# Hand-synchronised five-engine pipeline for a macaron block: MoE FFN, linear attention, MoE FFN over 16 token groups

A Trainium2 kernel in raw Bass, reviewed for correctness before it was run.

## The reference

~~~python
import numpy as np
import jax
import jax.numpy as jnp
def _softmax(x, axis=-1):
    return jax.nn.softmax(x, axis=axis)
def _gelu(x):
    return jax.nn.gelu(x, approximate=True)
def _silu(x):
    return jax.nn.silu(x)
def _sigmoid(x):
    return jax.nn.sigmoid(x)
def _layernorm(x, axis=-1, eps=1e-05):
    m = jnp.mean(x, axis=axis, keepdims=True)
    v = jnp.var(x, axis=axis, keepdims=True)
    return (x - m) / jnp.sqrt(v + eps)
def _scatter_add(tgt, idx, src, axis=0):
    return tgt.at[idx].add(src)
def _segment_sum(src, seg, n):
    return jax.ops.segment_sum(src, seg, n)
kernel_name = 'mk_macaron_d1_jaxref_r8_930874'
def setup_inputs(seed: int=0):
    np.random.seed(seed)
    _w = jnp.asarray
    def _L0_attn_setup():
        import jax, jax.numpy as jnp
        import numpy as np
        DIM = 128
        HEADS = 16
        HEAD_DIM = DIM // HEADS
        ROPE_BASE = 500000.0
        SCALE = HEAD_DIM ** (-0.5)
        def _rope_cos_sin(T, dtype=jnp.float32):
            inv_freq = 1.0 / ROPE_BASE ** (jnp.arange(0, HEAD_DIM, 2, dtype=jnp.float32) / HEAD_DIM)
            t = jnp.arange(T, dtype=jnp.float32)
            freqs = t[:, None] * inv_freq[None, :]
            emb = jnp.concatenate([freqs, freqs], axis=-1)
            return (jnp.cos(emb).astype(dtype), jnp.sin(emb).astype(dtype))
        def _rotate_half(x):
            x1, x2 = jnp.split(x, 2, axis=-1)
            return jnp.concatenate([-x2, x1], axis=-1)
        def _apply_rope(x, cos, sin):
            return x * cos + _rotate_half(x) * sin
        key = jax.random.key(seed)
        k1, k2, k3 = jax.random.split(key, 3)
        B, T = (4, 512)
        x = jax.random.normal(k1, (B, T, DIM), dtype=jnp.float32)
        W_qkv = jax.random.normal(k2, (DIM, 3 * DIM), dtype=jnp.float32) * DIM ** (-0.5)
        W_out = jax.random.normal(k3, (DIM, DIM), dtype=jnp.float32) * DIM ** (-0.5)
        return {'x': x, 'W_qkv': W_qkv, 'W_out': W_out}
    _L0_attn_in = _L0_attn_setup()
    def _L0_ffn_setup():
        import jax, jax.numpy as jnp
        import numpy as np
        N_EMBD = 128
        EXPERT_SIZES = [(4, 128), (4, 256)]
        TOP_K = 2
        B, S = (1, 256)
        WIDTHS = []
        for count, size in EXPERT_SIZES:
            WIDTHS += [size] * count
        OFFSETS = np.concatenate([[0], np.cumsum(WIDTHS)]).astype(np.int64)
        E = len(WIDTHS)
        TOTAL_W = int(OFFSETS[-1])
        MAX_W = max(WIDTHS)
        def _stack_experts(w1, w2):
            W1e, W2e = ([], [])
            for e in range(E):
                off, wd = (int(OFFSETS[e]), WIDTHS[e])
                pad = MAX_W - wd
                W1e.append(jnp.pad(w1[:, off:off + wd], ((0, 0), (0, pad))))
                W2e.append(jnp.pad(w2[off:off + wd, :], ((0, pad), (0, 0))))
            return (jnp.stack(W1e), jnp.stack(W2e))
        key = jax.random.key(seed)
        k1, k2, k3, k4 = jax.random.split(key, 4)
        x = jax.random.normal(k1, (B, S, N_EMBD), jnp.float32)
        router_w = jax.random.normal(k2, (E, N_EMBD), jnp.float32) * 0.02
        w1 = jax.random.truncated_normal(k3, -3.0, 3.0, (N_EMBD, TOTAL_W), jnp.float32) * 0.02
        w2 = jax.random.truncated_normal(k4, -3.0, 3.0, (TOTAL_W, N_EMBD), jnp.float32) * 0.02
        return {'x': x, 'router_w': router_w, 'w1': w1, 'w2': w2}
    _L0_ffn_in = _L0_ffn_setup()
    _d = {'L0_attn_x': _L0_attn_in['x'], 'L0_attn_W_qkv': _L0_attn_in['W_qkv'], 'L0_attn_W_out': _L0_attn_in['W_out'], 'L0_ffn_router_w': _L0_ffn_in['router_w'], 'L0_ffn_w1': _L0_ffn_in['w1'], 'L0_ffn_w2': _L0_ffn_in['w2']}
    _x0 = _d['L0_attn_x']
    _d['L0_attn_x'] = jax.random.normal(jax.random.fold_in(jax.random.key(seed), 1), (32, 256, 128), dtype=_x0.dtype)
    del _x0
    return _d
def reference(L0_attn_x, L0_attn_W_qkv, L0_attn_W_out, L0_ffn_router_w, L0_ffn_w1, L0_ffn_w2):
    def _L0_attn_ref(x, W_qkv, W_out):
        import jax, jax.numpy as jnp
        import numpy as np
        DIM = 128
        HEADS = 16
        HEAD_DIM = DIM // HEADS
        ROPE_BASE = 500000.0
        SCALE = HEAD_DIM ** (-0.5)
        def _rope_cos_sin(T, dtype=jnp.float32):
            inv_freq = 1.0 / ROPE_BASE ** (jnp.arange(0, HEAD_DIM, 2, dtype=jnp.float32) / HEAD_DIM)
            t = jnp.arange(T, dtype=jnp.float32)
            freqs = t[:, None] * inv_freq[None, :]
            emb = jnp.concatenate([freqs, freqs], axis=-1)
            return (jnp.cos(emb).astype(dtype), jnp.sin(emb).astype(dtype))
        def _rotate_half(x):
            x1, x2 = jnp.split(x, 2, axis=-1)
            return jnp.concatenate([-x2, x1], axis=-1)
        def _apply_rope(x, cos, sin):
            return x * cos + _rotate_half(x) * sin
        B, T, D = x.shape
        H, hd = (HEADS, HEAD_DIM)
        qkv = (x @ W_qkv).reshape(B, T, 3, H, hd).transpose(2, 0, 3, 1, 4)
        q, k, v = (qkv[0], qkv[1], qkv[2])
        cos, sin = _rope_cos_sin(T, q.dtype)
        q = _apply_rope(q, cos, sin)
        k = _apply_rope(k, cos, sin)
        q_feat = jax.nn.elu(q * SCALE) + 1.0
        k_feat = jax.nn.elu(k) + 1.0
        kv = jnp.einsum('bhtd,bhtv->bhdv', k_feat, v)
        k_sum = k_feat.sum(axis=2)
        denom = jnp.maximum(jnp.einsum('bhtd,bhd->bht', q_feat, k_sum), 1e-06)
        out = jnp.einsum('bhtd,bhdv->bhtv', q_feat, kv) / denom[..., None]
        out = out.transpose(0, 2, 1, 3).reshape(B, T, D)
        return out @ W_out
    def _L0_ffn_ref(x, router_w, w1, w2):
        import jax, jax.numpy as jnp
        import numpy as np
        N_EMBD = 128
        EXPERT_SIZES = [(4, 128), (4, 256)]
        TOP_K = 2
        B, S = (1, 256)
        WIDTHS = []
        for count, size in EXPERT_SIZES:
            WIDTHS += [size] * count
        OFFSETS = np.concatenate([[0], np.cumsum(WIDTHS)]).astype(np.int64)
        E = len(WIDTHS)
        TOTAL_W = int(OFFSETS[-1])
        MAX_W = max(WIDTHS)
        def _stack_experts(w1, w2):
            W1e, W2e = ([], [])
            for e in range(E):
                off, wd = (int(OFFSETS[e]), WIDTHS[e])
                pad = MAX_W - wd
                W1e.append(jnp.pad(w1[:, off:off + wd], ((0, 0), (0, pad))))
                W2e.append(jnp.pad(w2[off:off + wd, :], ((0, pad), (0, 0))))
            return (jnp.stack(W1e), jnp.stack(W2e))
        b, s, d = x.shape
        xf = x.reshape(-1, d)
        logits = xf @ router_w.T
        probs = jax.nn.sigmoid(logits.astype(jnp.float32))
        topw, sel = jax.lax.top_k(probs, TOP_K)
        topw = topw / (topw.sum(-1, keepdims=True) + 1e-20)
        topw = topw.astype(x.dtype)
        onehot = sel[:, :, None] == jnp.arange(E)[None, None, :]
        combine = jnp.sum(topw[:, :, None] * onehot, axis=1)
        W1e, W2e = _stack_experts(w1, w2)
        h = jnp.einsum('td,edw->tew', xf, W1e)
        h = jnp.square(jax.nn.relu(h))
        y = jnp.einsum('tew,ewd->ted', h, W2e)
        out = jnp.einsum('ted,te->td', y, combine)
        return out.reshape(b, s, d)
    x = L0_attn_x
    x = x + 0.5 * _L0_ffn_ref(_layernorm(x, axis=-1), L0_ffn_router_w, L0_ffn_w1, L0_ffn_w2)
    x = x + _L0_attn_ref(_layernorm(x, axis=-1), L0_attn_W_qkv, L0_attn_W_out)
    x = x + 0.5 * _L0_ffn_ref(_layernorm(x, axis=-1), L0_ffn_router_w, L0_ffn_w1, L0_ffn_w2)
    return x
_drawn_inputs = setup_inputs
def setup_inputs(seed=0):
    import zlib
    import numpy as np
    out = dict(_drawn_inputs(seed))
    spreads = {}
    factors = {'L0_ffn_router_w': 5.616, 'L0_ffn_w1': 5.345, 'L0_ffn_w2': 4.917}
    for name, (base, spread) in spreads.items():
        noise = np.random.default_rng([zlib.crc32(name.encode()), seed]).standard_normal(out[name].shape)
        drawn = base * np.exp(spread * noise) if base else spread * noise
        out[name] = jnp.asarray(drawn.astype(out[name].dtype))
    for name, factor in factors.items():
        out[name] = (out[name] * factor).astype(out[name].dtype)
    return out
~~~

## The kernel

A first version; none has passed the check yet.

The kernel runs the whole macaron layer with `x` resident in SBUF, streaming 16 groups of 512 tokens through three streams, `f1`, `at` and `f2`, with the second FFN seven groups behind the first. Every compute engine executes one static `iteration(t, par)` schedule, and explicit semaphores count completed groups. The up and QKV projections use hi/lo float32r splits to keep near-fp32 accuracy. Top-2 routing is computed by pairwise ranking, and expert sums and layer-norm scalars go to GpSimd. `runs()` turns iterations with the same set of live stages into hardware loops.

~~~python
from contextlib import ExitStack
import numpy as np
import concourse.bass as bass
from concourse import mybir
F32 = mybir.dt.float32
F32R = mybir.dt.float32r
ALU = mybir.AluOpType
ACT = mybir.ActivationFunctionType
AX = mybir.AxisListType
B, T, D = 32, 256, 128
P = 128
RT = T // P
BG = 2
TG = BG * RT
NTOK = TG * P
NG = B // BG
NT = B * RT
HEADS, HD = 16, 8
HALF = HD // 2
WIDTHS = [128] * 4 + [256] * 4
EXP = len(WIDTHS)
WTOT = sum(WIDTHS)
NC = WTOT // P
CQ = NC // TG
TOPK = 2
EH = EXP // 2
KVW = D + HEADS
ROPE_BASE = 500000.0
EPS = 1e-5
SHIFT = 7
T_FIRST, T_LAST = -3, NG + SHIFT - 1
CHUNKS = []
for w_ in WIDTHS:
    CHUNKS.append((sum(k for _, k in CHUNKS), w_ // P))
class Step:
    def __init__(self, i, a, c, trips):
        self.i, self.a, self.c, self.trips = i, a, c, trips
    def __add__(self, k):
        return Step(self.i, self.a, self.c + k, self.trips)
    def __sub__(self, k):
        return self + (-k)
    def __mul__(self, k):
        return Step(self.i, self.a * k, self.c * k, self.trips)
    @property
    def last(self):
        return self.c + self.a * (self.trips - 1)
    @property
    def value(self):
        return self.i * self.a + self.c
def first(v):
    return v.c if isinstance(v, Step) else v
def last(v):
    return v.last if isinstance(v, Step) else v
def value(v):
    return v.value if isinstance(v, Step) else v
def need(eng, sem, v):
    if isinstance(v, Step):
        assert v.c > 0
        eng.wait_ge(sem, v.value)
    elif v > 0:
        eng.wait_ge(sem, v)
def live(n):
    return first(n) >= 0 and last(n) < NG
def done(n):
    if last(n) <= 0:
        return 0
    if first(n) >= NG:
        return NG
    assert first(n) >= 0 and last(n) <= NG
    return n
def stages(t):
    ns = [t + 3, t + 2, t + 1, t, t - 1, t - 2, t - 3]
    ns += [t + 3 - SHIFT, t + 2 - SHIFT, t + 1 - SHIFT, t - SHIFT]
    return tuple((n >= 0) + (n > 0) + (n >= NG) for n in ns)
def runs():
    out = []
    for t in range(T_FIRST, T_LAST + 1, 2):
        kind = (stages(t), stages(t + 1))
        if out and out[-1][2] == kind and kind[0] == kind[1]:
            out[-1][1] += 1
        else:
            out.append([t, 1, kind])
    return [(t, trips) for t, trips, _ in out]
def pipeline(eng, iteration):
    for t0, trips in runs():
        if trips == 1:
            for u in range(2):
                iteration(t0 + u, (t0 + u) % 2)
        else:
            with eng.Fori(0, trips) as i:
                for u in range(2):
                    iteration(Step(i, 2, t0 + u, trips), (t0 + u) % 2)
def constant_columns():
    inv = (1.0 / ROPE_BASE ** (np.arange(0, HD, 2, dtype=np.float32) / np.float32(HD))).astype(np.float32)
    ang = np.arange(T, dtype=np.float32)[:, None] * inv[None, :]
    cos, sin = np.cos(ang).astype(np.float32), np.sin(ang).astype(np.float32)
    col_f = np.arange(D) % HALF
    sign = np.where(np.arange(D) < D // 2, -1.0, 1.0).astype(np.float32)
    cos_k, sin_k = cos[:, col_f], sin[:, col_f] * sign
    scale = np.float32(HD ** -0.5)
    tok = (RT * np.arange(P)[None, :] + np.arange(RT)[:, None]).ravel()
    head_qk = (np.arange(D) % (D // 2)) // HALF
    head_v = np.arange(D) // HD
    a, b = np.arange(EXP)[:, None], np.arange(EXP)[None, :]
    parts = {
        "ident": np.eye(P),
        "cos_q": cos_k[tok].T * scale,
        "sin_q": sin_k[tok].T * scale,
        "cos_k": cos_k.reshape(P, RT * D),
        "sin_k": sin_k.reshape(P, RT * D),
        "same_head": head_qk[:, None] == head_v[None, :],
        "in_head": head_qk[:, None] == np.arange(HEADS)[None, :],
        "before": np.broadcast_to((b < a).reshape(1, EXP * EXP), (P, EXP * EXP)),
        "after": np.broadcast_to(EXP - 1 - np.arange(EXP)[None, :], (P, EXP)),
    }
    where, at = {}, 0
    for name, v in parts.items():
        where[name] = (at, at + v.shape[1])
        at += v.shape[1]
    return np.concatenate([np.asarray(v, np.float32) for v in parts.values()], 1), where
CONST, WHERE = constant_columns()
def build(nc, x_in, wqkv, wout, router, w1, w2, const, out):
    ctx = ExitStack()
    with ctx:
        def sb(name, shape, dt=F32):
            return ctx.enter_context(nc.sbuf_tensor(name, shape, dt))
        def sem(name):
            return ctx.enter_context(nc.semaphore(name))
        FFN = ("f1", "f2")
        STREAMS = ("f1", "at", "f2")
        x_sb = sb("x_sb", [P, NT, D])
        con = sb("con", [P, CONST.shape[1]])
        w1_hi = sb("w1_hi", [P, WTOT], F32R)
        w1_lo = sb("w1_lo", [P, WTOT], F32R)
        w2_sb = sb("w2_sb", [P, NC, D])
        router_sb = sb("router_sb", [P, P])
        wq_hi, wq_lo = sb("wq_hi", [P, 2, D], F32R), sb("wq_lo", [P, 2, D], F32R)
        wkv_hi, wkv_lo = sb("wkv_hi", [P, 2 * D], F32R), sb("wkv_lo", [P, 2 * D], F32R)
        wout_sb = sb("wout_sb", [P, D])
        h_sb = {s: [sb(f"h_{s}{u}", [P, NC, NTOK]) for u in range(2)] for s in FFN}
        early = h_sb["f2"][0][:].rearrange("p c t -> p (c t)")
        w1_raw, wqkv_raw = early[:, 0:WTOT], early[:, WTOT:WTOT + 3 * D]
        xn = {s: sb(f"xn_{s}", [P, TG, D]) for s in STREAMS}
        xT = sb("xT", [P, NTOK])
        xT = {s: xT for s in STREAMS}
        nx = {"f1": 2, "at": 1, "f2": 2}
        x_hi = {s: [sb(f"x_hi_{s}{u}", [P, NTOK], F32R) for u in range(nx[s])] for s in STREAMS}
        x_lo = {s: [sb(f"x_lo_{s}{u}", [P, NTOK], F32R) for u in range(nx[s])] for s in STREAMS}
        bn = {s: sb(f"bn_{s}", [P, TG, 6]) for s in STREAMS}
        mv = {s: sb(f"mv_{s}", [P, TG, 2]) for s in STREAMS}
        ve = {s: sb(f"ve_{s}", [P, TG]) for s in STREAMS}
        nm = {s: sb(f"nm_{s}", [P, TG]) for s in STREAMS}
        rstd = {s: sb(f"rstd_{s}", [P, TG]) for s in STREAMS}
        nbias = {s: sb(f"nbias_{s}", [P, TG]) for s in STREAMS}
        c_eps, c_mhalf, c_mone = sb("c_eps", [P, TG]), sb("c_mhalf", [P, TG]), sb("c_mone", [P, TG])
        ex = {s: sb(f"ex_{s}", [P, TG, EXP]) for s in FFN}
        prob = {s: sb(f"prob_{s}", [P, TG, EXP]) for s in FFN}
        geq = {s: sb(f"geq_{s}", [P, TG, EXP, EXP]) for s in FFN}
        ahead = {s: sb(f"ahead_{s}", [P, TG, EXP, EXP + 1]) for s in FFN}
        r1 = {s: sb(f"r1_{s}", [P, TG, EXP]) for s in FFN}
        r2 = {s: sb(f"r2_{s}", [P, TG, EXP]) for s in FFN}
        chosen = {s: sb(f"chosen_{s}", [P, TG, EXP]) for s in FFN}
        tot = {s: sb(f"tot_{s}", [P, TG]) for s in FFN}
        cw = {s: [sb(f"cw_{s}{u}", [P, TG, EXP]) for u in range(2)] for s in FFN}
        prod = [sb(f"prod{i}", [P, EXP, D]) for i in range(2)]
        t1, t2, t3 = sb("t1", [P, EXP // 2, D]), sb("t2", [P, EXP // 4, D]), sb("t3", [P, D])
        qa, qb = sb("qa", [P, BG, T]), sb("qb", [P, BG, T])
        eq = qb
        qf = sb("qf", [P, NTOK])
        ka, kb = sb("ka", [P, TG, D]), sb("kb", [P, TG, D])
        ek = kb
        kf = sb("kf", [P, TG, D])
        v_sb = sb("v_sb", [P, TG, D + 1])
        kvm = sb("kvm", [P, BG, KVW])
        den = sb("den", [P, TG, HEADS])
        rden = sb("rden", [P, TG, HEADS])
        attn = sb("attn", [P, TG, D])
        attnT = attn[:].rearrange("p k d -> p (k d)")
        def cc(name):
            a, b = WHERE[name]
            return con[:, a:b]
        ident = cc("ident")
        cos_q = cc("cos_q").unsqueeze(1).to_broadcast([P, BG, T])
        sin_q = cc("sin_q").unsqueeze(1).to_broadcast([P, BG, T])
        cos_k = cc("cos_k").rearrange("p (r d) -> p r d", r=RT)
        sin_k = cc("sin_k").rearrange("p (r d) -> p r d", r=RT)
        same_head = cc("same_head").unsqueeze(1).to_broadcast([P, BG, D])
        in_head = cc("in_head").unsqueeze(1).to_broadcast([P, BG, HEADS])
        before = cc("before").rearrange("p (a b) -> p a b", a=EXP)
        after = cc("after")
        bank = [ctx.enter_context(nc.psum_tensor(f"bank{i}", [P, 512], F32)) for i in range(8)]
        tp = bank[0]
        hp = bank[1:3]
        yp = bank[3:5]
        a0, a1, a2 = bank[5:8]
        s_load = [sem(f"s_load{u}") for u in range(2)]
        s_w1, s_w2, s_con, s_wqkv, s_small = (sem(n) for n in ("s_w1", "s_w2", "s_con", "s_wqkv", "s_small"))
        s_store = sem("s_store")
        s_w1hi, s_w1lo, s_wa_hi, s_wa_lo = (sem(n) for n in ("s_w1hi", "s_w1lo", "s_wa_hi", "s_wa_lo"))
        s_zero, s_pconst, s_set = sem("s_zero"), sem("s_pconst"), sem("s_set")
        def per(name, keys):
            return {s: sem(f"s_{name}_{s}") for s in keys}
        s_bn = per("bn", STREAMS)
        s_mv = per("mv", STREAMS)
        s_ve = per("ve", STREAMS)
        s_rstd = per("rstd", STREAMS)
        s_nb = per("nb", STREAMS)
        s_xn = per("xn", STREAMS)
        s_t = per("t", STREAMS)
        s_xT = per("xT", STREAMS)
        s_hi = per("hi", STREAMS)
        s_lo = per("lo", STREAMS)
        s_logit = per("logit", FFN)
        s_ex = per("ex", FFN)
        s_rt = per("rt", FFN)
        s_geq = per("geq", FFN)
        s_ahead = per("ahead", FFN)
        s_cw = per("cw", FFN)
        s_p1 = per("p1", FFN)
        s_relu = per("relu", FFN)
        s_sq = per("sq", FFN)
        s_p2 = per("p2", FFN)
        s_prod = per("prod", FFN)
        s_t1, s_t2, s_t3 = per("t1", FFN), per("t2", FFN), per("t3", FFN)
        s_x = per("x", FFN)
        names = "q qr qa qb xq eq qf kv ka kb v xk ek kf state kvm kvs nd den rden attn at atT y x2".split()
        A = {n: sem(f"s_a_{n}") for n in names}
        RSTEPS = 8
        other = {"f1": "f2", "f2": "f1"}
        off = {"f1": 0, "f2": SHIFT}
        x_dram = x_in.rearrange("b (p r) d -> p b (r d)", r=RT)
        o_dram = out.rearrange("b (p r) d -> p b (r d)", r=RT)
        x_rows = x_sb[:].rearrange("p (b r) d -> p b (r d)", r=RT)
        block = ctx.enter_context(nc.Block())
        @block.sync
        def _(sp):
            def load(n, u):
                need(sp, s_load[u], (n - u) * 8)
                g = value(n)
                sp.dma_start(x_rows[:, bass.ds(g * BG, BG), :], x_dram[:, bass.ds(g * BG, BG), :]) \
                    .then_inc(s_load[u], 16)
            for u in range(2):
                load(u, u)
            with sp.Fori(0, NG // 2 - 1) as i:
                for u in range(2):
                    load(Step(i, 2, 2 + u, NG // 2 - 1), u)
            with sp.Fori(0, NG) as i:
                n = Step(i, 1, 0, NG)
                need(sp, s_x["f2"], n * TG + TG)
                g = value(n)
                sp.dma_start(o_dram[:, bass.ds(g * BG, BG), :], x_rows[:, bass.ds(g * BG, BG), :]) \
                    .then_inc(s_store, 16)
            sp.wait_ge(s_store, NG * 16)
        @block.tensor
        def _(pe):
            mm = nc.tensor.matmul
            def tp_free(t, pos):
                n1, na, n2 = t + 2, t - 2, t + 2 - SHIFT
                need(pe, s_ex["f1"], done(n1 + 1 if pos > 0 else n1))
                need(pe, s_xT["at"], done(na + 1 if pos > 1 else na))
                need(pe, s_ex["f2"], done(n2))
            def transpose(s, n, t, pos):
                if not live(n):
                    return
                need(pe, s_xn[s], n + 1)
                tp_free(t, pos)
                for k in range(TG):
                    i = nc.tensor.transpose(tp[:, k * P:(k + 1) * P], xn[s][:, k, :], ident)
                i.then_inc(s_t[s], 1)
            def logits(s, n):
                if not live(n):
                    return
                need(pe, s_xT[s], n + 1)
                for k in range(TG):
                    i = mm(tp[:, k * P:(k + 1) * P], xT[s][:, k * P:(k + 1) * P], router_sb[:], start=True, stop=True)
                i.then_inc(s_logit[s], 1)
            def up(s, n, c, u, t):
                if not live(n):
                    return
                if c == 0:
                    need(pe, s_lo[s], n + 1)
                if c < 2:
                    need(pe, s_relu[other[s]], done(t + 1 + (1 if s == "f2" else 0) - off[other[s]]) * NC)
                need(pe, s_relu[s], n * NC + (c - 1 if c >= 2 else 0))
                w = slice(c * P, (c + 1) * P)
                o = hp[c % 2][:]
                mm(o, w1_hi[:, w], x_hi[s][u][:], start=True, stop=False)
                mm(o, w1_hi[:, w], x_lo[s][u][:], start=False, stop=False)
                mm(o, w1_lo[:, w], x_hi[s][u][:], start=False, stop=True).then_inc(s_p1[s], 1)
            def down(s, n, j, half, u, t):
                if not live(n):
                    return
                if j == 0 and half == 0:
                    need(pe, s_sq[s], n * TG + TG)
                if j == 0:
                    need(pe, s_prod[other[s]], done(t + (1 if s == "f2" else 0) - off[other[s]]) * (2 * TG))
                need(pe, s_prod[s], n * (2 * TG) + (2 * j + half - 1))
                for e in range(half * EH, (half + 1) * EH):
                    c0, k = CHUNKS[e]
                    for c in range(c0, c0 + k):
                        i = mm(yp[half][:, (e % EH) * D:(e % EH + 1) * D], h_sb[s][u][:, c, j * P:(j + 1) * P],
                               w2_sb[:, c, :], start=(c == c0), stop=(c == c0 + k - 1))
                i.then_inc(s_p2[s], 1)
            def quarter(s, t, j, par):
                n2 = t - off[s]
                u = (par + off[s]) % 2
                up(s, n2 + 1, CQ * j, 1 - u, t)
                up(s, n2 + 1, CQ * j + 1, 1 - u, t)
                down(s, n2, j, 0, u, t)
                up(s, n2 + 1, CQ * j + 2, 1 - u, t)
                down(s, n2, j, 1, u, t)
            def split_product(o, parts):
                for k, (a, b) in enumerate(parts):
                    i = mm(o, a, b, start=(k == 0), stop=(k == len(parts) - 1))
                return i
            def q_proj(n, rot, o):
                hi, lo = x_hi["at"][0][:], x_lo["at"][0][:]
                return split_product(o, [(wq_hi[:, rot, :], hi), (wq_hi[:, rot, :], lo), (wq_lo[:, rot, :], hi)])
            def q(n):
                if not live(n):
                    return
                need(pe, s_lo["at"], n + 1)
                need(pe, A["attn"], n)
                q_proj(n, 0, a0[:]).then_inc(A["q"], 1)
            def q_rotated(n):
                if not live(n):
                    return
                need(pe, A["atT"], n)
                q_proj(n, 1, a1[:]).then_inc(A["qr"], 1)
            def kv(n, b):
                if not live(n):
                    return
                if b == 0:
                    need(pe, A["x2"], n)
                else:
                    need(pe, A["qa"], n + 1)
                for r in range(RT):
                    c = slice((b * RT + r) * P, (b * RT + r + 1) * P)
                    hi, lo = x_hi["at"][0][:, c], x_lo["at"][0][:, c]
                    i = split_product((a2, a0)[b][:, r * 2 * D:(r + 1) * 2 * D],
                                      [(hi, wkv_hi[:]), (lo, wkv_hi[:]), (hi, wkv_lo[:])])
                i.then_inc(A["kv"], 1)
            def state(n):
                if not live(n):
                    return
                need(pe, A["kf"], n + 1)
                need(pe, A["v"], n * BG + BG)
                for b in range(BG):
                    for r in range(RT):
                        k = b * RT + r
                        i = mm(a1[:, b * 2 * D:b * 2 * D + D + 1], kf[:, k, :], v_sb[:, k, :],
                               start=(r == 0), stop=(r == RT - 1))
                i.then_inc(A["state"], 1)
            def attend(n):
                if not live(n):
                    return
                need(pe, A["qf"], n + 1)
                need(pe, A["kvs"], n + 1)
                for b in range(BG):
                    for r in range(RT):
                        k = b * RT + r
                        i = mm((a2, a0)[b][:, r * 2 * D:r * 2 * D + KVW], qf[:, k * P:(k + 1) * P],
                               kvm[:, b, :], start=True, stop=True)
                i.then_inc(A["nd"], 1)
            def attn_transpose(n):
                if not live(n):
                    return
                need(pe, A["attn"], n + 1)
                for k in range(TG):
                    i = nc.tensor.transpose(a1[:, k * P:(k + 1) * P], attn[:, k, :], ident)
                i.then_inc(A["at"], 1)
            def out_proj(n):
                if not live(n):
                    return
                need(pe, A["atT"], n + 1)
                for k in range(TG):
                    i = mm(a2[:, k * D:(k + 1) * D], attnT[:, k * P:(k + 1) * P], wout_sb[:], start=True, stop=True)
                i.then_inc(A["y"], 1)
            pe.wait_ge(s_con, 16)
            pe.wait_ge(s_small, 48)
            pe.wait_ge(s_w2, 16)
            pe.wait_ge(s_w1lo, 1)
            pe.wait_ge(s_wa_lo, 1)
            pe.wait_ge(s_set, 1)
            def iteration(t, par):
                transpose("f1", t + 2, t, 0)
                quarter("f1", t, 0, par)
                state(t - 3)
                logits("f1", t + 2)
                quarter("f1", t, 1, par)
                attend(t - 3)
                quarter("f1", t, 2, par)
                attn_transpose(t - 3)
                transpose("at", t - 2, t, 1)
                quarter("f1", t, 3, par)
                out_proj(t - 3)
                transpose("f2", t + 2 - SHIFT, t, 2)
                quarter("f2", t, 0, par)
                q(t - 2)
                logits("f2", t + 2 - SHIFT)
                quarter("f2", t, 1, par)
                q_rotated(t - 2)
                quarter("f2", t, 2, par)
                kv(t - 2, 0)
                kv(t - 2, 1)
                quarter("f2", t, 3, par)
            pipeline(pe, iteration)
        @block.scalar
        def _(act):
            fn = nc.scalar.activation
            act.dma_start(w1_raw, w1).then_inc(s_w1, 16)
            act.dma_start(con[:], const).then_inc(s_con, 16)
            act.dma_start(w2_sb[:], w2.rearrange("(c p) d -> p c d", p=P)).then_inc(s_w2, 16)
            act.wait_ge(s_zero, 1)
            act.dma_start(router_sb[:, 0:EXP], router).then_inc(s_small, 16)
            act.dma_start(wout_sb[:], wout).then_inc(s_small, 32)
            act.dma_start(wqkv_raw, wqkv).then_inc(s_wqkv, 16)
            def norm(s, n):
                if not live(n):
                    return
                need(act, s_nb[s], n + 1)
                need(act, s_t[s], n)
                for k in range(TG):
                    tile = x_sb[:, bass.ds(value(n * TG + k), 1), :].rearrange("p a d -> p (a d)")
                    i = fn(xn[s][:, k, :], tile, ACT.Identity, bias=nbias[s][:, k:k + 1], scale=rstd[s][:, k:k + 1])
                i.then_inc(s_xn[s], 1)
            def evacuate_x(s, n, t, pos):
                if not live(n):
                    return
                need(act, s_t[s], n + 1)
                for q, m in (("f1", t + 2), ("at", t - 2), ("f2", t + 2 - SHIFT)):
                    need(act, s_lo[q], done(m + 1 if STREAMS.index(q) < pos else m))
                fn(xT[s][:], tp[:], ACT.Copy).then_inc(s_xT[s], 1)
            def exp_logits(s, n):
                if not live(n):
                    return
                need(act, s_logit[s], n + 1)
                need(act, s_rt[s], n * RSTEPS)
                l = tp[:].rearrange("p (k e) -> p k e", k=TG)[:, :, 0:EXP]
                fn(ex[s][:], l, ACT.Exp, scale=-1.0).then_inc(s_ex[s], 1)
            def hidden(s, t, j, par):
                n = t + 1 - off[s]
                if not live(n):
                    return
                u = (par + 1 + off[s]) % 2
                for c in range(CQ * j, CQ * (j + 1)):
                    need(act, s_p1[s], n * NC + c + 1)
                    fn(h_sb[s][u][:, c, :], hp[c % 2][:], ACT.Relu).then_inc(s_relu[s], 1)
                need(act, s_relu[s], n * NC + CQ * (j + 1))
                h = h_sb[s][u][:, CQ * j:CQ * (j + 1), :]
                fn(h, h, ACT.Square).then_inc(s_sq[s], 1)
            def exp_q(n):
                if live(n):
                    need(act, A["xq"], n + 1)
                    fn(eq[:], qa[:], ACT.Exp, bias=minus_one[:, 0:1]).then_inc(A["eq"], 1)
            def exp_k(n):
                if live(n):
                    need(act, A["xk"], n + 1)
                    fn(ek[:], ka[:], ACT.Exp, bias=minus_one[:, 0:1]).then_inc(A["ek"], 1)
            def copy_v(n):
                if not live(n):
                    return
                for b in range(BG):
                    need(act, A["kv"], n * BG + b + 1)
                    if b == 0:
                        need(act, A["state"], n)
                    src = (a2, a0)[b][:].rearrange("p (r c) -> p r c", r=RT)[:, :, D:2 * D]
                    fn(v_sb[:, b * RT:(b + 1) * RT, 0:D], src, ACT.Copy).then_inc(A["v"], 1)
            def copy_attnT(n):
                if live(n):
                    need(act, A["at"], n + 1)
                    fn(attnT, a1[:], ACT.Copy).then_inc(A["atT"], 1)
            act.wait_ge(s_pconst, 1)
            def iteration(t, par):
                evacuate_x("f1", t + 2, t, 0)
                hidden("f1", t, 0, par)
                exp_logits("f1", t + 2)
                hidden("f1", t, 1, par)
                norm("f1", t + 3)
                hidden("f1", t, 2, par)
                copy_attnT(t - 3)
                evacuate_x("at", t - 2, t, 1)
                hidden("f1", t, 3, par)
                evacuate_x("f2", t + 2 - SHIFT, t, 2)
                hidden("f2", t, 0, par)
                exp_logits("f2", t + 2 - SHIFT)
                norm("at", t - 1)
                hidden("f2", t, 1, par)
                hidden("f2", t, 2, par)
                exp_q(t - 2)
                norm("f2", t + 3 - SHIFT)
                copy_v(t - 2)
                hidden("f2", t, 3, par)
                exp_k(t - 2)
            minus_one = c_mone
            pipeline(act, iteration)
        @block.gpsimd
        def _(pool):
            gp = nc.gpsimd
            gp.memset(router_sb[:], 0.0).then_inc(s_zero, 1)
            gp.memset(c_eps[:], EPS)
            gp.memset(c_mhalf[:], -0.5)
            gp.memset(c_mone[:], -1.0).then_inc(s_pconst, 1)
            pool.wait_ge(s_pconst, 1)
            def inv_std(s, n):
                if not live(n):
                    return
                need(pool, s_mv[s], n + 1)
                gp.tensor_tensor(ve[s][:], mv[s][:, :, 1], c_eps[:], ALU.add).then_inc(s_ve[s], 1)
                gp.tensor_tensor(nm[s][:], mv[s][:, :, 0], c_mone[:], ALU.mult).then_inc(s_ve[s], 1)
                need(pool, s_ve[s], n * 2 + 2)
                gp.tensor_tensor(rstd[s][:], ve[s][:], c_mhalf[:], ALU.pow).then_inc(s_rstd[s], 1)
                need(pool, s_rstd[s], n + 1)
                gp.tensor_tensor(nbias[s][:], nm[s][:], rstd[s][:], ALU.mult).then_inc(s_nb[s], 1)
            def low_part(s, n, par):
                if not live(n):
                    return
                u = par if nx[s] == 2 else 0
                need(pool, s_hi[s], n + 1)
                gp.tensor_tensor(x_lo[s][u][:], xT[s][:], x_hi[s][u][:].bitcast(F32), ALU.subtract).then_inc(s_lo[s], 1)
            def masked_comparison(s, n):
                if not live(n):
                    return
                need(pool, s_geq[s], n + 1)
                for k in range(TG):
                    i = gp.tensor_tensor(ahead[s][:, k, :, 0:EXP], geq[s][:, k, :, :], before, ALU.mult)
                i.then_inc(s_ahead[s], 1)
            def sum_experts(s, t, j):
                n = t - off[s]
                if not live(n):
                    return
                need(pool, s_prod[s], n * (2 * TG) + (2 * j + 2))
                p = prod[j % 2]
                gp.tensor_tensor(t1[:], p[:, 0:4, :], p[:, 4:8, :], ALU.add).then_inc(s_t1[s], 1)
                need(pool, s_t1[s], n * TG + j + 1)
                gp.tensor_tensor(t2[:], t1[:, 0:2, :], t1[:, 2:4, :], ALU.add).then_inc(s_t2[s], 1)
                need(pool, s_t2[s], n * TG + j + 1)
                need(pool, s_x[s], n * TG + j)
                if j == 0:
                    o = other[s]
                    need(pool, s_x[o], done(t + (1 if s == "f2" else 0) - off[o]) * TG)
                gp.tensor_tensor(t3[:], t2[:, 0, :], t2[:, 1, :], ALU.add).then_inc(s_t3[s], 1)
                need(pool, s_t3[s], n * TG + j + 1)
                tile = x_sb[:, bass.ds(value(n * TG + j), 1), :].rearrange("p a d -> p (a d)")
                gp.tensor_tensor(tile, t3[:], tile, ALU.add).then_inc(s_x[s], 1)
            def iteration(t, par):
                low_part("f1", t + 2, par)
                sum_experts("f1", t, 0)
                masked_comparison("f1", t + 2)
                sum_experts("f1", t, 1)
                inv_std("f1", t + 3)
                sum_experts("f1", t, 2)
                low_part("at", t - 2, 0)
                sum_experts("f1", t, 3)
                low_part("f2", t + 2 - SHIFT, (par + SHIFT) % 2)
                inv_std("at", t - 1)
                sum_experts("f2", t, 0)
                masked_comparison("f2", t + 2 - SHIFT)
                sum_experts("f2", t, 1)
                inv_std("f2", t + 3 - SHIFT)
                sum_experts("f2", t, 2)
                sum_experts("f2", t, 3)
            pipeline(pool, iteration)
        @block.vector
        def _(dve):
            v = nc.vector
            dve.wait_ge(s_w1, 16)
            v.tensor_copy(w1_hi[:], w1_raw).then_inc(s_w1hi, 1)
            dve.wait_ge(s_w1hi, 1)
            v.tensor_tensor(w1_lo[:], w1_raw, w1_hi[:].bitcast(F32), ALU.subtract).then_inc(s_w1lo, 1)
            v.memset(v_sb[:, :, D:D + 1], 1.0)
            dve.wait_ge(s_con, 16)
            for s in FFN:
                for k in range(TG):
                    i = v.tensor_copy(ahead[s][:, k, :, EXP], after)
            i.then_inc(s_set, 1)
            dve.wait_ge(s_wqkv, 16)
            wq, wkv = wqkv_raw[:, 0:D], wqkv_raw[:, D:3 * D]
            h2 = D // 2
            v.tensor_copy(wq_hi[:, 0, :], wq)
            v.tensor_copy(wq_hi[:, 1, 0:h2], wq[:, h2:D])
            v.tensor_copy(wq_hi[:, 1, h2:D], wq[:, 0:h2])
            v.tensor_copy(wkv_hi[:], wkv).then_inc(s_wa_hi, 1)
            dve.wait_ge(s_wa_hi, 1)
            v.tensor_tensor(wq_lo[:, 0, :], wq, wq_hi[:, 0, :].bitcast(F32), ALU.subtract)
            v.tensor_tensor(wq_lo[:, 1, 0:h2], wq[:, h2:D], wq_hi[:, 1, 0:h2].bitcast(F32), ALU.subtract)
            v.tensor_tensor(wq_lo[:, 1, h2:D], wq[:, 0:h2], wq_hi[:, 1, h2:D].bitcast(F32), ALU.subtract)
            v.tensor_tensor(wkv_lo[:], wkv, wkv_hi[:].bitcast(F32), ALU.subtract).then_inc(s_wa_lo, 1)
            def stats(s, n, par):
                if not live(n):
                    return
                if s == "f1":
                    need(dve, s_load[par], n * 8 + (16 - 8 * par))
                elif s == "at":
                    need(dve, s_x["f1"], n * TG + TG)
                else:
                    need(dve, A["x2"], n + 1)
                need(dve, s_nb[s], n)
                for k in range(TG):
                    tile = x_sb[:, bass.ds(value(n * TG + k), 1), :].rearrange("p a d -> p (a d)")
                    i = v.bn_stats(bn[s][:, k, :], tile)
                i.then_inc(s_bn[s], 1)
                need(dve, s_bn[s], n + 1)
                for k in range(TG):
                    i = v.bn_aggr(mv[s][:, k, :], bn[s][:, k, :])
                i.then_inc(s_mv[s], 1)
            def high_part(s, n, par):
                if not live(n):
                    return
                u = par if nx[s] == 2 else 0
                need(dve, s_xT[s], n + 1)
                v.tensor_copy(x_hi[s][u][:], xT[s][:]).then_inc(s_hi[s], 1)
            def probabilities(s, n):
                if not live(n):
                    return
                need(dve, s_ex[s], n + 1)
                v.tensor_scalar(r1[s][:], ex[s][:], 1.0, None, ALU.add).then_inc(s_rt[s], 1)
                need(dve, s_rt[s], n * RSTEPS + 1)
                v.reciprocal(prob[s][:], r1[s][:]).then_inc(s_rt[s], 1)
                need(dve, s_rt[s], n * RSTEPS + 2)
                for k in range(TG):
                    i = v.tensor_tensor(geq[s][:, k, :, :], prob[s][:, k, :].unsqueeze(1).to_broadcast([P, EXP, EXP]),
                                        prob[s][:, k, :].unsqueeze(2).to_broadcast([P, EXP, EXP]), ALU.is_ge)
                i.then_inc(s_geq[s], 1)
            def top_two(s, n):
                if not live(n):
                    return
                need(dve, s_ahead[s], n + 1)
                v.reduce_sum(r1[s][:], ahead[s][:], axis=AX.X).then_inc(s_rt[s], 1)
                for k in range(TG):
                    i = v.reduce_sum(r2[s][:, k, :], ahead[s][:, k, :, 0:EXP].rearrange("p a b -> p b a"), axis=AX.X)
                i.then_inc(s_rt[s], 1)
                need(dve, s_rt[s], n * RSTEPS + 4)
                v.tensor_tensor(r1[s][:], r1[s][:], r2[s][:], ALU.subtract).then_inc(s_rt[s], 1)
                need(dve, s_rt[s], n * RSTEPS + 5)
                v.scalar_tensor_tensor(chosen[s][:], r1[s][:], float(TOPK), prob[s][:], ALU.is_lt, ALU.mult) \
                    .then_inc(s_rt[s], 1)
                need(dve, s_rt[s], n * RSTEPS + 6)
                v.reduce_sum(tot[s][:], chosen[s][:], axis=AX.X).then_inc(s_rt[s], 1)
                need(dve, s_rt[s], n * RSTEPS + 7)
                v.tensor_scalar(tot[s][:], tot[s][:], 1e-20, 2.0, ALU.add, ALU.mult).then_inc(s_rt[s], 1)
            def expert_weights(s, n, par):
                if not live(n):
                    return
                need(dve, s_rt[s], n * RSTEPS + 8)
                v.reciprocal(r2[s][:, :, 0], tot[s][:]).then_inc(s_cw[s], 1)
                need(dve, s_cw[s], n * 2 + 1)
                v.tensor_tensor(cw[s][par][:], chosen[s][:], r2[s][:, :, 0:1].to_broadcast([P, TG, EXP]), ALU.mult) \
                    .then_inc(s_cw[s], 1)
            def weigh(s, t, j, half, par):
                n = t - off[s]
                if not live(n):
                    return
                need(dve, s_p2[s], n * (2 * TG) + (2 * j + half + 1))
                if j == 0 and half == 0:
                    need(dve, s_cw[s], n * 2 + 2)
                if half == 0:
                    need(dve, s_t1[s], n * TG + (j - 1))
                    if j < 2:
                        o = other[s]
                        need(dve, s_t1[o], done(t + (1 if s == "f2" else 0) - off[o]) * TG + (j - 1))
                u = (par + off[s]) % 2
                e = slice(half * EH, (half + 1) * EH)
                v.tensor_tensor(prod[j % 2][:, e, :], yp[half][:].rearrange("p (e d) -> p e d", e=EH),
                                cw[s][u][:, j, e].unsqueeze(2).to_broadcast([P, EH, D]), ALU.mult).then_inc(s_prod[s], 1)
            def rope_q_cos(n):
                if live(n):
                    need(dve, A["q"], n + 1)
                    need(dve, A["qf"], n)
                    v.tensor_tensor(qa[:], a0[:].rearrange("p (b t) -> p b t", b=BG), cos_q, ALU.mult).then_inc(A["qa"], 1)
            def rope_q_sin(n):
                if not live(n):
                    return
                need(dve, A["qr"], n + 1)
                v.tensor_tensor(qb[:], a1[:].rearrange("p (b t) -> p b t", b=BG), sin_q, ALU.mult).then_inc(A["qb"], 1)
                need(dve, A["qb"], n + 1)
                v.scalar_tensor_tensor(qa[:], qa[:], 1.0, qb[:], ALU.add, ALU.add).then_inc(A["xq"], 1)
            def q_features(n):
                if live(n):
                    need(dve, A["eq"], n + 1)
                    need(dve, A["nd"], n)
                    v.scalar_tensor_tensor(qf[:].rearrange("p (b t) -> p b t", b=BG), eq[:], 1.0, qa[:], ALU.min, ALU.max) \
                        .then_inc(A["qf"], 1)
            def rope_k(n, b):
                if not live(n):
                    return
                need(dve, A["kv"], n * BG + b + 1)
                if b == 0:
                    need(dve, A["kf"], n)
                k = (a2, a0)[b][:].rearrange("p (r c) -> p r c", r=RT)[:, :, 0:D]
                tiles = slice(b * RT, (b + 1) * RT)
                v.tensor_tensor(ka[:, tiles, :], k, cos_k, ALU.mult).then_inc(A["ka"], 1)
                swapped = k.rearrange("p r (w c) -> p r w c", w=2)[:, :, ::-1, :]
                v.tensor_tensor(kb[:, tiles, :].rearrange("p r (w c) -> p r w c", w=2), swapped,
                                sin_k.rearrange("p r (w c) -> p r w c", w=2), ALU.mult).then_inc(A["kb"], 1)
                if b == BG - 1:
                    need(dve, A["kb"], n * BG + BG)
                    v.scalar_tensor_tensor(ka[:], ka[:], 1.0, kb[:], ALU.add, ALU.add).then_inc(A["xk"], 1)
            def k_features(n):
                if live(n):
                    need(dve, A["ek"], n + 1)
                    v.scalar_tensor_tensor(kf[:], ek[:], 1.0, ka[:], ALU.min, ALU.max).then_inc(A["kf"], 1)
            def mask_state(n):
                if not live(n):
                    return
                need(dve, A["state"], n + 1)
                st = a1[:].rearrange("p (b c) -> p b c", b=BG)
                v.tensor_tensor(kvm[:, :, 0:D], st[:, :, 0:D], same_head, ALU.mult).then_inc(A["kvm"], 1)
                v.tensor_tensor(kvm[:, :, D:KVW], st[:, :, D:D + 1].to_broadcast([P, BG, HEADS]), in_head, ALU.mult) \
                    .then_inc(A["kvs"], 1)
            def normalise(n):
                if not live(n):
                    return
                need(dve, A["nd"], n + 1)
                for b in range(BG):
                    nd = (a2, a0)[b][:].rearrange("p (r c) -> p r c", r=RT)
                    i = v.tensor_scalar(den[:, b * RT:(b + 1) * RT, :], nd[:, :, D:KVW], 1e-6, None, ALU.max)
                i.then_inc(A["den"], 1)
                need(dve, A["den"], n + 1)
                v.reciprocal(rden[:], den[:]).then_inc(A["rden"], 1)
                need(dve, A["rden"], n + 1)
                for b in range(BG):
                    nd = (a2, a0)[b][:].rearrange("p (r c) -> p r c", r=RT)
                    i = v.tensor_tensor(attn[:, b * RT:(b + 1) * RT, :].rearrange("p r (h c) -> p r h c", h=HEADS),
                                        nd[:, :, 0:D].rearrange("p r (h c) -> p r h c", h=HEADS),
                                        rden[:, b * RT:(b + 1) * RT, :].unsqueeze(3).to_broadcast([P, RT, HEADS, HD]),
                                        ALU.mult)
                i.then_inc(A["attn"], 1)
            def add_attention(n):
                if live(n):
                    need(dve, A["y"], n + 1)
                    tiles = x_sb[:, bass.ds(value(n * TG), TG), :]
                    v.tensor_tensor(tiles, a2[:].rearrange("p (k d) -> p k d", k=TG), tiles, ALU.add).then_inc(A["x2"], 1)
            def iteration(t, par):
                p2 = (par + SHIFT) % 2
                k_features(t - 3)
                high_part("f1", t + 2, par)
                weigh("f1", t, 0, 0, par)
                weigh("f1", t, 0, 1, par)
                mask_state(t - 3)
                probabilities("f1", t + 2)
                weigh("f1", t, 1, 0, par)
                stats("f1", t + 3, (par + 1) % 2)
                weigh("f1", t, 1, 1, par)
                top_two("f1", t + 2)
                weigh("f1", t, 2, 0, par)
                normalise(t - 3)
                weigh("f1", t, 2, 1, par)
                high_part("at", t - 2, 0)
                weigh("f1", t, 3, 0, par)
                weigh("f1", t, 3, 1, par)
                expert_weights("f1", t + 2, par)
                add_attention(t - 3)
                high_part("f2", t + 2 - SHIFT, p2)
                stats("at", t - 1, 0)
                weigh("f2", t, 0, 0, par)
                weigh("f2", t, 0, 1, par)
                rope_q_cos(t - 2)
                probabilities("f2", t + 2 - SHIFT)
                weigh("f2", t, 1, 0, par)
                stats("f2", t + 3 - SHIFT, 0)
                weigh("f2", t, 1, 1, par)
                rope_q_sin(t - 2)
                top_two("f2", t + 2 - SHIFT)
                weigh("f2", t, 2, 0, par)
                weigh("f2", t, 2, 1, par)
                rope_k(t - 2, 0)
                rope_k(t - 2, 1)
                weigh("f2", t, 3, 0, par)
                q_features(t - 2)
                weigh("f2", t, 3, 1, par)
                expert_weights("f2", t + 2 - SHIFT, p2)
            pipeline(dve, iteration)
_INS = ["x", "wqkv", "wout", "router", "w1", "w2", "const"]
def kernel(L0_attn_x, L0_attn_W_qkv, L0_attn_W_out, L0_ffn_router_w, L0_ffn_w1, L0_ffn_w2):
    import concourse.bacc as bacc
    from concourse.bass_utils import run_bass_kernel_spmd
    w = np.asarray(L0_attn_W_qkv).reshape(D, 3, HEADS, 2, HALF)
    qk = w[:, 0:2].transpose(0, 1, 3, 2, 4).reshape(D, 2 * D)
    arrays = {
        "x": np.ascontiguousarray(L0_attn_x),
        "wqkv": np.ascontiguousarray(np.concatenate([qk, w[:, 2].reshape(D, D)], 1)),
        "wout": np.ascontiguousarray(L0_attn_W_out),
        "router": np.ascontiguousarray(np.asarray(L0_ffn_router_w).T),
        "w1": np.ascontiguousarray(L0_ffn_w1),
        "w2": np.ascontiguousarray(L0_ffn_w2),
        "const": CONST,
    }
    nc = bacc.Bacc("TRN2", target_bir_lowering=False, num_devices=1,
                   dynamic_dma_scratch_size=1024)
    aps = [nc.dram_tensor(f"in_{n}", arrays[n].shape, F32, kind="ExternalInput").ap() for n in _INS]
    out = nc.dram_tensor("out_x", (B, T, D), F32, kind="ExternalOutput").ap()
    build(nc, *aps, out)
    r = run_bass_kernel_spmd(nc, [{f"in_{n}": arrays[n] for n in _INS}], core_ids=[0])
    return r.results[0]["out_x"]
~~~

## The check

The check is the build for the chip, then a run in the instruction-level simulator with its race detector on. The run must end, and the outputs must be finite and agree with the reference within bounds. The ways it can end:

A. it passes
B. a data race: two accesses to the same memory (SBUF, PSUM or DRAM) that nothing orders, a PSUM bank conflict among them
C. a semaphore race: a wait that different increments can meet, or an increment or clear that is not ordered with a wait and can change what the wait sees
D. deadlock or hang: instructions wait on each other for ever, whether the build finds the cycle, the simulator stops, or the run times out
E. NaN or inf turns up in an output or on the way
F. wrong values: finite, but they differ from the reference by more than the check allows
G. a read of memory that was never written or still holds another tile's data, or an access out of bounds
H. the build refuses the kernel: no space, an operand or instruction that the hardware rules do not allow, or a check of the builder such as low-precision accumulation
I. the chip stops the program with an error

## The review, before the run

**Space.** The SBUF tensors add up to about 225,400 bytes per partition: 98,304 for `h_sb`, 32,768 for `x_sb`, 20,480 for `x_hi`/`x_lo`. With `dynamic_dma_scratch_size=1024`, 224 KiB leaves 228,352, so they fit with under 3 KB spare. All eight PSUM banks are named, one 2 KiB bank each. About 100 semaphores are used, and the highest value is 256 (`s_store`).

**Loop algebra.** `stages` lists every offset from t+3 to t-7 and separates n<0, n=0, interior and n>=NG. Only the pairs 9..12 merge, as one loop of two trips. Every `Step` there has n between 2 and 15, so `assert v.c > 0` and the asserts in `done` hold. Every `done` argument (t+3, t+2, t+1, t-1, t-6, t-7 and so on) is in the list.

**tp and the shared xT.** `tp_free` waits for the previous reader in all three positions. `evacuate_x` waits `s_lo` of all three streams, with m+1 for those earlier in the iteration. The logits read of `xT` is closed because ACT has already run `exp_logits`. Safe.

**hp, h_sb.** `n * NC + (c - 1 ...)` is exactly the relu of c-2. The cross-stream wait for c<2 covers f2 through t-7 or f1 through t+1. `h_sb` parities match between `hidden` and `down`. The raw weights staged in `h_sb["f2"][0]` are consumed before PE passes `s_w1lo` and `s_wa_lo`.

**yp, prod, t1..t3.** `2 * j + half - 1` is the previous use of the same half. `s_t1 >= n*TG + j-1` frees `prod[j % 2]`. Expert accumulation groups in one bank run one after another, so a later `start` cannot hurt an open group.

**Attention banks.** a0 goes q → kv(1) → attend, ordered by `qa`, then `kf`/`v`/`kvs`, then `attn`. a1 goes state → transpose → q_rotated, ordered by `attn`, `atT` and `kf`. a2 goes attend → out_proj → kv(0), ordered by `atT` and `x2`. `attn` is overwritten by `attnT` only after `A["at"]`.

**Layer-norm scalars.** No direct wait protects `rstd`/`nbias` from the previous `norm`. Pool runs `low_part(s, n-1)` before `inv_std(s, n)`, and that chain passes through PE's `s_xn` wait, so it is ordered.

**Same-engine hazards.** The r1, r2, tot and chosen steps wait on `s_rt` 1 to 8 and on `s_cw`. Reuse of r2 is ordered through `s_geq` → `s_ahead`. `cw[par]` is rewritten after the last `weigh`, behind the wait on its own `reciprocal`.

**Semaphore counts.** `n * 8 + (16 - 8 * par)` equals 16 per load of that parity, and each load waits for its predecessor. `s_small` is waited at the full 48, and `s_store` at its total.

**Deadlock.** Walking the 21 PE, 20 ACT, 16 Pool and 37 DVE steps of one iteration gives a consistent order. The tightest path is `up` c=11 → relu c=9, behind `copy_v` and `exp_q`; neither needs that `up`.

**Numerics and layout.** Token order 2p+r matches `tok` and `cos_k.reshape`. The half-split q/k columns match `sign`, `head_qk` and the swapped weights. `max(min(exp x,1), x+1)` is elu+1. The rank counts break ties by lower index, and the factor 2.0 in `tot` gives the 0.5. `router_sb` is zeroed first, and the ones column of `v_sb` is set before `s_set`.

**Least trusted.** `copy_v` on ACT and `rope_k` on DVE read the same bank, a2 or a0, after the same `A["kv"]` count, and nothing orders them. The bytes are disjoint and both are reads, so it is no ordinary race. The Trainium skill's "PSUM — Partial Sum Buffer" page says ScalarE and VectorE reads of one bank and quadrant do collide on silicon. Only a detector that counts read against read would object. Smaller doubts are the `::-1` slice, `ALU.pow` on GpSimd, and the 32 increment on one DMA.

A 0.58, B 0.18, C 0.02, D 0.03, E 0.01, F 0.05, G 0.02, H 0.10, I 0.01

Forecast: A

## The result

The version failed with a data race.

~~~text
PsumBankConflict: PSUM bank conflict (core 0): Activation READ(bank7) and the earlier DVE READ(bank7) both use PSUM bank 7, partitions 0-31, and nothing orders them: the earlier instruction is DVE instruction #203 and engine Activation is only synchronized with DVE instructions through #201. Two engines may not access one 2048-byte PSUM bank within the same 32-partition quadrant at the same time, reads included and whether or not their bytes overlap (here partitions 0-127 on DVE and 0-127 on Activation): the bank is one single-ported RAM per partition and the hardware does not arbitrate. On trn2 the NEFF runs to completion and NRT reports TRAINIUM_NC_ERROR_TYPE_PSUM_COLLISION (NRT_EXEC_COMPLETED_WITH_ERR, code 1004), a colliding read can return corrupted data and a colliding Activation or DVE write is mostly dropped; measured for every pairing of a PE write, an Activation read or write and a DVE read or write in one block, clean across quadrants and across banks. Order the two with a semaphore wait, or put them on different banks. (neuron-cc's scheduler fences such pairs, in a pass concourse does not run; Tile serializes the accesses to each PSUM bank.)
Prior Instruction I-8470 : DVE TensorTensor out=[dt.float32@kb_set:[[512, 128], [1, 256]]] in=[dt.float32@bank7_set+64:[[512, 128], [256, 2], [-64, 2], [1, 64]], dt.float32@con_set+896:[[1368, 128], [1, 256]]] op=AluOpType.mult  update:S[s_a_kb]++1
Current Instruction I-4677 : ACT Activation wait:S[s_a_kv]>=1 out=[dt.float32@v_sb_set:[[516, 128], [129, 2], [1, 128]]] in=[dt.float32@bank7_set+128:[[512, 128], [256, 2], [1, 128]], 0, 1, 0] func=ActivationFunctionType.Copy  update:S[s_a_v]++1
~~~

## The repair

A later version passed the same check. Against the failing version:

~~~diff
--- before.py
+++ after.py
@@ -196,6 +196,7 @@
         s_load = [sem(f"s_load{u}") for u in range(2)]
         s_w1, s_w2, s_con, s_wqkv, s_small = (sem(n) for n in ("s_w1", "s_w2", "s_con", "s_wqkv", "s_small"))
         s_store = sem("s_store")
+        s_gate = sem("s_gate")
         s_w1hi, s_w1lo, s_wa_hi, s_wa_lo = (sem(n) for n in ("s_w1hi", "s_w1lo", "s_wa_hi", "s_wa_lo"))
         s_zero, s_pconst, s_set = sem("s_zero"), sem("s_pconst"), sem("s_set")
         def per(name, keys):
@@ -461,7 +462,7 @@
                 if not live(n):
                     return
                 for b in range(BG):
-                    need(act, A["kv"], n * BG + b + 1)
+                    need(act, A["kb"], n * BG + b + 1)
                     if b == 0:
                         need(act, A["state"], n)
                     src = (a2, a0)[b][:].rearrange("p (r c) -> p r c", r=RT)[:, :, D:2 * D]
@@ -489,8 +490,8 @@
                 hidden("f2", t, 2, par)
                 exp_q(t - 2)
                 norm("f2", t + 3 - SHIFT)
+                hidden("f2", t, 3, par)
                 copy_v(t - 2)
-                hidden("f2", t, 3, par)
                 exp_k(t - 2)
             minus_one = c_mone
             pipeline(act, iteration)
@@ -596,11 +597,13 @@
                 else:
                     need(dve, A["x2"], n + 1)
                 need(dve, s_nb[s], n)
+                dve.sem_inc(s_gate, 1)
                 for k in range(TG):
                     tile = x_sb[:, bass.ds(value(n * TG + k), 1), :].rearrange("p a d -> p (a d)")
                     i = v.bn_stats(bn[s][:, k, :], tile)
                 i.then_inc(s_bn[s], 1)
                 need(dve, s_bn[s], n + 1)
+                dve.sem_inc(s_gate, 1)
                 for k in range(TG):
                     i = v.bn_aggr(mv[s][:, k, :], bn[s][:, k, :])
                 i.then_inc(s_mv[s], 1)
~~~

## Which parts matter

Each of these was run through the same check:

- only the part of the repair at lines 199 to 199 (from `s_w1hi, s_w1lo, s_wa_hi, s_wa_lo = (sem(n) for n in ("s_w1hi", "s_w1lo`) of the failing version: failed with a data race, as before
- only the part of the repair at lines 464 to 464 (from `need(act, A["kv"], n * BG + b + 1)`) of the failing version: passed the check
- only the part of the repair at lines 492 to 493 (from `copy_v(t - 2)`) of the failing version: failed with a data race, as before

## Why

**The fault.** `kv(n, b)` on PE writes one PSUM bank, `(a2, a0)[b]`, and raises `A["kv"]`. Two engines then read that bank.

On DVE, `rope_k` waits `need(dve, A["kv"], n * BG + b + 1)` and reads columns `0:D` of each row block twice. The first read is for `ka`, the second is the `swapped` read for `kb`.

On ACT, `copy_v` waits `need(act, A["kv"], n * BG + b + 1)` and reads columns `D:2 * D` with `fn(v_sb[:, b * RT:(b + 1) * RT, 0:D], src, ACT.Copy)`. Both waits pass on the same PE increment. For b = 0 the added `A["state"]` wait orders ACT behind PE, not behind this DVE work.

**How the message comes about.** `a0, a1, a2 = bank[5:8]` makes `a2` bank 7. The ACT instruction carries `wait:S[s_a_kv]>=1`. With BG = 2 the wait value is 2n + b + 1, so this is n = 0 and b = 0. `copy_v(t - 2)` then puts it at t = 2, before the hardware loop over t = 9 to 12.

The other side is the TensorTensor into `kb_set`, with `update:S[s_a_kb]++1`. It is the swapped read, as its step of -64 shows. Both span partitions 0-127. The bytes differ (`bank7_set+64` walked backwards against `bank7_set+128`), but the rule is per bank and quadrant, reads included. ACT had learned of DVE only through #201, and the `kb` read is #203.

The missing edge is only between these two readers:
- PE's write comes before both, through `A["kv"]`.
- DVE's next read of bank 7 is in `normalise`. It follows `attend`, which needs `A["kvs"]`, which needs `A["state"]`. `state` waits `A["v"]` up to `n * BG + BG`, so ACT has finished by then.

For b = 1 the same code leaves the same gap on `a0` (bank 5). The run stopped before showing it.

**The repair.** The line that removes the fault is `need(act, A["kb"], n * BG + b + 1)`. `A["kb"]` rises once per `rope_k` call, on that call's second and last read of the bank. The count n * BG + b + 1 therefore means that DVE has finished its `rope_k` reads of this bank for this n and b. `A["kv"]` is still implied, because `rope_k` waited for it first. This change alone passed the check. It is a real ordering on both banks and does not merely silence the detector.

It causes no cycle. `copy_v` now waits for `rope_k(t - 2, b)`. On DVE that stands behind `weigh("f2", t, 2, 1, par)`, and on PE `kv` stands behind `quarter("f2", t, 2, par)`. Those ups need `hidden` only through j = 2, which ACT has already run before `copy_v`.

**What has nothing to do with it.** Moving `copy_v` after `hidden("f2", t, 3, par)` failed as before when run alone: it places no edge from `rope_k` to `copy_v`. With the new wait it lets ACT do that `hidden` instead of idling behind DVE; whether it saves time is not run. Declaring `s_gate` alone also failed as before. The two `dve.sem_inc(s_gate, 1)` lines were not run by themselves. No wait on `s_gate` appears in the repair, and the check passes without them.

**Not settled.** The purpose of `s_gate` is not shown. Whether bank 5 would have been reported next is not run.

## On a chip

Yes, whenever the two reads overlap in time. The Trainium skill's "PSUM — Partial Sum Buffer" page reports ScalarE read against VectorE read on one bank and quadrant, disjoint columns included, raising `PSUM_COLLISION` on every measured execute, with colliding readers mostly getting wrong data, so `v_sb`, `ka` or `kb` could be corrupted. Whether these two instructions would overlap in this schedule on a chip is not run.

## The review in hindsight

The review found the exact pair under "Least trusted": `copy_v` and `rope_k` read one bank "after the same `A["kv"]` count, and nothing orders them". It also cited the page saying that such reads collide. It then chose A, with 0.18 on B.

The step that went wrong is the forecast drawn from "The bytes are disjoint and both are reads, so it is no ordinary race" and "Only a detector that counts read against read would object." Neither sentence is refuted by the result, but choosing A assumed, without support, that the race detector does not count read against read. The stated failure class B names a PSUM bank conflict explicitly, and the cited page counts reads against reads. No line of code closed the suspicion.

The earlier paragraph "Attention banks" covered who writes each bank and when it is free again. It did not list every pair of different engines on the bank. Doing so shows that this case stands alone: `tp` and `hp` are read only by ACT, `yp` only by DVE, and `a1` by DVE or ACT after separate PE writes. Only `a2` and `a0` after `kv` have two readers on two engines for one PE write. Comparing the two wait lines, both on `A["kv"]` with the same value, shows the missing edge.

Its claim that the space, counts and deadlock paths were sound agrees with the one-line repair passing.

## What to carry to other kernels

For each PSUM bank and 32-partition quadrant, list every engine that touches it from one PE write to the next, both writes included, and require an ordering edge between each pair of different engines, two readers included, even on disjoint columns. Waiting for the same producer count does not order two consumers with each other. Let the second wait on a semaphore raised by the first consumer's last access to the bank; changing only the program order on one engine did not help here.
